# A change to a kernel

A Trainium2 kernel in raw Bass for eight cores. Each change is traced through the code before it is run; then its result is given, and at the end why.

## The inputs

The reference program's inputs, by name, type and shape, before any split over the cores:

~~~text
L0_attn_x: float32 [4, 4096, 1024]
L0_attn_Wqkv_w: float32 [3072, 1024]
L0_attn_Wqkv_b: float32 [3072]
L0_attn_out_w: float32 [1024, 1024]
L0_attn_out_b: float32 [1024]
L0_ffn_wqkv: float32 [2, 1024, 1536]
L0_ffn_q_scale: float32 [2, 64]
L0_ffn_k_scale: float32 [2, 64]
L0_ffn_wo: float32 [2, 512, 1024]
L0_ffn_ln_g: float32 [2, 1024]
L0_ffn_ln_b: float32 [2, 1024]
L0_ffn_w1: float32 [2, 1024, 5460]
L0_ffn_b1: float32 [2, 5460]
L0_ffn_w2: float32 [2, 2730, 1024]
L0_ffn_b2: float32 [2, 1024]
L1_attn_Wq: float32 [1024, 1024]
L1_attn_Wk: float32 [1024, 1024]
L1_attn_Wv: float32 [1024, 1024]
L1_ffn_weight: float32 [1024, 1024]
L1_ffn_gate_w: float32 [8, 1024]
L1_ffn_lora_U: float32 [8, 16, 1024]
L1_ffn_lora_V: float32 [8, 1024, 16]
~~~

## The kernel

This version passes the check below. Parts that the changes do not touch are left out, as marked.

~~~python
import contextlib
import numpy as np
import concourse.bass as bass
import concourse.mybir as mybir
from concourse.bass_utils import run_bass_kernel_spmd
F32 = mybir.dt.float32
BF16 = mybir.dt.bfloat16
AF = mybir.ActivationFunctionType
ALU = mybir.AluOpType
AX = mybir.AxisListType
TIL = 128
NT = 32
# ... lines 13 to 15 left out
D = 1024
NEG = -1.0e30
EPS = 1e-5
XWN = 5
class Sig:
    def __init__(self, sem, name, values):
        self.sem = sem
        self.name = name
        self.values = values
        self.count = 0
    def up(self, event, by=1):
        self.count += by
        self.values[(self.name, event)] = self.count
        return self.sem, by
    def up16(self, event):
        return self.up(event, 16)
    def at(self, event):
        return self.sem, self.values.get((self.name, event), 1)
    def now(self):
        return self.sem, self.count
# ... lines 36 to 39 left out
    def wait_ge(self, sem, value):
        if self.met.get(sem.name, 0) < value:
            self.met[sem.name] = value
            self.engine.wait_ge(sem, value)
def chunks4(lo, hi, w=4):
    return [list(range(j, min(hi, j + w))) for j in range(lo, hi, w)]
# ... lines 46 to 59 stand in the diff
class Program:
    def __init__(self, nc, ctx, values):
        self.nc = nc
        E = ctx.enter_context
        def din(name, shape, dt=F32):
# ... lines 65 to 74 stand in the diff
        self.causalT_d = din("causalT", [TIL, TIL])
        self.fpart_d = din("fpart", [TIL, NT])
        self.mask_base_d = din("mask_base", [TIL, 640])
# ... lines 78 to 85 stand in the diff
        self.w_ffn_qkv_d = din("w_ffn_qkv", [2, D, 1536])
        self.w_ffn_wo_d = din("w_ffn_wo", [2, 512, D])
        self.w_ffn_w1_d = din("w_ffn_w1", [2, D, 5460])
        self.w_ffn_w2_d = din("w_ffn_w2", [2, 2730, D])
# ... lines 90 to 103 left out
        self.x1_d = dint("x1_d", [NTOK, D])
        self.y_d = dint("y_d", [NTOK, D])
# ... lines 106 to 119 stand in the diff
        wv_res = self.wv_res = sb("wv_res", [TIL, 8, D], BF16)
        woT_res = self.woT_res = sb("woT_res", [TIL, 8, D], BF16)
# ... lines 122 to 128 left out
        self.o_tok = sb("o_tok", [TIL, D], BF16)
# ... lines 130 to 132 left out
        self.statm = sb("statm", [TIL, 64], F32)
        self.stati = sb("stati", [TIL, 64], F32)
        a_tile = self.a_tile = sb("a_tile", [TIL, 4, D], BF16)
        self.junk = sb("junk", [TIL, D], F32)
        self.cst = sb("cst", [TIL, 4], F32)
        self.ynorm = sb("ynorm", [TIL, D], F32)
# ... lines 139 to 155 stand in the diff
        def flat(t):
            return t[:].rearrange("p a b -> p (a b)")
        self.v_roll = flat(v_blk).rearrange("p (a b) -> p a b", b=512)
        self.kT_roll = flat(ktok_blk).rearrange("p (a b) -> p a b", b=1024)
        self.qT2 = flat(a_tile)[:, 0:2048].rearrange("p (a b) -> p a b", b=512)
        self.qfb = flat(a_tile)[:, 2048:4096].rearrange("p (a b) -> p a b", b=512)
        xflat = xhT[:].rearrange("p a b c -> p (a b c)")
# ... lines 163 to 170 left out
        self.kraw = flat(kT_blk).bitcast(F32).rearrange("p (a b) -> p a b", b=512)
        self.hT_ring = EXT2[:, 0:2064].rearrange("p (a b) -> p a b", b=1032)
# ... lines 173 to 180 stand in the diff
        self.vprev = a_tile[:, 0, :]
        self.kTprev = a_tile[:, 1, :].rearrange("p (a b) -> p a b", b=TIL)
        self.PS_MM = ps("PS_MM", [TIL, 2, 512], F32)
        self.PS_S = ps("PS_S", [TIL, 1024], F32)
        self.PS_O = ps("PS_O", [TIL, 2, 512], F32)
        self.PS_ST = ps("PS_ST", [TIL, 512], F32)
# ... lines 187 to 193 stand in the diff
            return self.wffn_v[:, qq * 512:(qq + 1) * 512]
        return self.wffn2[:, (qq - 16) * 512:(qq - 15) * 512]
# ... lines 196 to 209 left out
def qk_lo(b):
    return 0 if A_BLOCKS[b][0] >= X1_LO else 8
def parity_heads(g):
    return [2 * k + g % 2 for k in range(4 * (g // 2), 4 * (g // 2) + 4)]
# ... lines 214 to 240 stand in the diff
    w.wait_ge(*S["cast_in"].at("ident"))
    e.dma_start(out=p.frow_b, in_=p.frow_d).then_inc(*S["cast_in"].up16("frow"))
    w.wait_ge(*S["cast_in"].at("frow"))
    e.dma_start(out=p.biasq_b, in_=p.b_qkv_d).then_inc(*S["cast_in"].up16("biasq"))
    w.wait_ge(*S["cast_in"].at("biasq"))
    e.dma_start(out=p.biaso_b, in_=p.b_out_d).then_inc(*S["cast_in"].up16("biaso"))
    for a in range(8):
# ... lines 248 to 255 stand in the diff
            if b or ni >= 10:
                w.wait_ge(*S["projected"].at(("A", b, ni - 2) if ni >= qk_lo(b) + 2
                                             else ("A", b - 1, 14 + ni % 2)))
# ... lines 259 to 269 stand in the diff
            d, part = qq // 3, qq % 3
            e.dma_start(out=p.wffn_rhs(d, part),
                        in_=p.w_ffn_qkv_d[l, d * TIL:(d + 1) * TIL, part * 512:(part + 1) * 512]
                        ).then_inc(*S["wres_in"].up16(("B", l, qq)))
        for c in range(4):
            for nh in range(2):
                e.dma_start(out=p.wo_rhs(c, nh),
                            in_=p.w_ffn_wo_d[l, c * TIL:(c + 1) * TIL, nh * 512:(nh + 1) * 512]
                            ).then_inc(*S["wres_in"].up16(("B", l, "o", c, nh)))
        e.dma_start(out=p.mask_base[:], in_=p.mask_base_d).then_inc(*S["cast_in"].up16(("mask", l)))
        for j in range(Q_LO[l], NT):
            if 15 <= j <= 18:
                if j > 15:
# ... lines 283 to 293 stand in the diff
        e.dma_start(out=p.wv_res[:, a, :], in_=p.w_l1v_d[a * TIL:(a + 1) * TIL, :]).then_inc(*S["wres_in"].up16(("E", a)))
    w.wait_ge(*S["cast_in"].now())
    e.dma_start(out=p.mask_base[:, 0:256], in_=p.m1_base_d).then_inc(*S["cast_in"].up16("m1"))
    e.dma_start(out=p.maskcur[:, 0:256], in_=p.m1_sp_d).then_inc(*S["mask_in"].up16("m1"))
    for b in range(len(E_BLOCKS)):
        for ni in range(16):
            ring = ni % 2
            wd = p.w_l1q_d if ni < 8 else p.w_l1k_d
# ... lines 302 to 317 left out
def sync_program(p, e):
    S, w = p.S, Waiter(e)
# ... lines 320 to 322 left out
    def load_x(j, src, tag):
# ... lines 324 to 326 left out
        e.dma_start(out=p.XW[:, j % XWN, :], in_=src[j * TIL:(j + 1) * TIL, :]
                    ).then_inc(*S["x_in%d" % (j % XWN)].up16((tag, j)))
    def store_x(j, dst, tag, ready):
        w.wait_ge(*ready)
# ... lines 331 to 346 stand in the diff
                if j + XWN < NT:
                    load_x(j + XWN, p.xin, "A")
            else:
                w.wait_ge(*S["dve"].at(("A", b, ii, "norm")))
                w.wait_ge(*S["act_stat"].at(("A", b, "sq", ii)))
                e.dma_start(out=p.XW[:, j % XWN, :], in_=p.xin[(j + XWN) * TIL:(j + XWN + 1) * TIL, :]
                            ).then_inc(*S["x_in%d" % (j % XWN)].up16(("A", j + XWN)))
# ... lines 354 to 361 stand in the diff
        src, kv_lo = (p.x1_d, X1_LO) if l == 0 else (p.xl2_d, 12)
        blocks = ffn_attn_blocks(l)
        for bi, tiles in enumerate(blocks):
# ... lines 365 to 370 left out
            for j in tiles:
# ... lines 372 to 376 left out
                else:
# ... lines 378 to 381 left out
                    e.dma_start(out=p.A2W[:, j % 4, :], in_=src[j * TIL:(j + 1) * TIL, :]
                                ).then_inc(*S["a2_in%d" % (j % 4)].up16(("B", l, j)))
            for j in tiles:
                if j >= Q_LO[l]:
                    w.wait_ge(*S["dve"].at(("B", l, j, "y", 1)))
                    e.dma_start(out=p.y_d[j * TIL:(j + 1) * TIL, :], in_=p.ynorm[:]
# ... lines 388 to 453 stand in the diff
        load_x(j, p.x1_d, "D")
        if j - 4 >= OUT_LO:
            w.wait_ge(*S["dve"].at(("D", j - 4, "y")))
        e.dma_start(out=p.A2W[:, j % 4, :], in_=p.z_d[j * TIL:(j + 1) * TIL, :]
                    ).then_inc(*S["a2_in%d" % (j % 4)].up16(("D", j)))
# ... lines 459 to 480 left out
    for j in range(OUT_LO, NT):
# ... lines 482 to 484 left out
        if j + XWN < NT:
# ... lines 486 to 491 stand in the diff
        last = e.transpose(out, src(c), p.identb[:])
    return last
def pe_program(p, e):
    S, w = p.S, Waiter(e)
# ... lines 496 to 499 left out
    for b, tiles in enumerate(A_BLOCKS):
        nb = len(tiles)
        cols = nb * TIL
        ring = b % 2
        lo = tiles[0] * TIL
        for ii, j in enumerate(tiles):
# ... lines 506 to 518 left out
        for ni in range(qk_lo(b), 16):
# ... lines 520 to 532 left out
        for ii, j in enumerate(tiles):
# ... lines 534 to 548 left out
        for ii, j in enumerate(tiles):
# ... lines 550 to 572 left out
        for ii, j in enumerate(tiles):
# ... lines 574 to 620 left out
def pe_ffn_attn(p, e, w, l):
    S = p.S
    q_lo = Q_LO[l]
    blocks = ffn_attn_blocks(l)
    kv_lo = blocks[0][0]
# ... lines 626 to 634 left out
    for bi, tiles in enumerate(blocks):
        g = 0
        for ii, j in enumerate(tiles):
# ... lines 638 to 656 left out
        for ii, j in enumerate(tiles):
# ... lines 658 to 669 left out
        for ii, j in enumerate(tiles):
# ... lines 671 to 688 left out
            for h in range(8):
# ... lines 690 to 699 left out
                for t5 in range(5):
                    mm = e.matmul(p.PS_O[:, j % 2, h * 64:(h + 1) * 64], p.PT5[:, t5, :],
# ... lines 702 to 710 left out
            for nh in range(2):
                for c in range(4):
                    mm = e.matmul(p.PS_MM[:, nh, :], p.oT2[:, c, :], p.wo_rhs(c, nh), start=(c == 0), stop=(c == 3))
# ... lines 714 to 763 stand in the diff
    w.wait_ge(*S["wres_in"].at(("E", 7)))
    for b, tiles in enumerate(E_BLOCKS):
        nb = len(tiles)
        cols = nb * TIL
        ring = b % 2
        for ii, j in enumerate(tiles):
# ... lines 770 to 776 left out
        for ni in range(16):
# ... lines 778 to 784 left out
            for d in range(8):
                mm = e.matmul(p.PS_MM[:, ni % 2, 0:cols], p.wqk_buf[:, ni % 2, d, :], p.xhT[:, ring, d, 0:cols],
                              start=(d == 0), stop=(d == 7))
            mm.then_inc(*S["projected"].up(("E", b, ni)))
        for ii, j in enumerate(tiles):
            for nh in range(2):
                w.wait_ge(*S["dve"].at(("E", b, "k", 14 + nh) if ii == 0 else ("E", j - 1, "v", nh)))
                for d in range(8):
                    mm = e.matmul(p.PS_MM[:, nh, :], p.xhT[:, ring, d, ii * TIL:(ii + 1) * TIL],
# ... lines 794 to 798 left out
        for ii, j in enumerate(tiles):
# ... lines 800 to 834 left out
    S = p.S
# ... lines 836 to 863 left out
def act_squares(p, e, w, src, col, ready, event):
    S = p.S
    w.wait_ge(*ready)
    w.wait_ge(*S["act_stat"].now())
    e.activation(p.junk[:, 0:src.shape[-1]], src, AF.Square, bias=0.0, scale=1.0,
                 accum_out=p.stat[:, col:col + 1]).then_inc(*S["act_stat"].up(event))
def act_sqrt(p, e, w, sl, event):
    S = p.S
    w.wait_ge(*S["dve"].at(event + ("var",)))
    e.activation(p.stat2[:, sl], p.stat[:, sl], AF.Sqrt, bias=0.0, scale=1.0
                 ).then_inc(*S["act_stat"].up(event + ("std",)))
def act_copy(p, e, out, src, scale=1.0):
    return e.activation(out, src, AF.Identity, bias=0.0, scale=scale)
def act_program(p, e):
    S, w = p.S, Waiter(e)
    w.wait_ge(*S["dve"].at("init"))
    for b, tiles in enumerate(A_BLOCKS):
        nb = len(tiles)
        cols = nb * TIL
        if b:
            w.wait_ge(*S["dve"].at(("A", tiles[0] - 1, "x1") if qk_lo(b - 1) == 0 else ("A", b - 1, 3, "norm")))
        for ii, j in enumerate(tiles):
            act_squares(p, e, w, p.XW[:, j % XWN, :], ii, S["x_in%d" % (j % XWN)].at(("A", j)), ("A", b, "sq", ii))
        act_sqrt(p, e, w, slice(0, nb), ("A", b))
        for ni in range(qk_lo(b), 8):
# ... lines 889 to 921 left out
    for b, tiles in enumerate(D_BLOCKS):
        for ii, j in enumerate(tiles):
            act_squares(p, e, w, p.A2W[:, j % 4, :], ii, S["a2_in%d" % (j % 4)].at(("D", j)), ("D", b, "sq", ii))
        act_sqrt(p, e, w, slice(0, len(tiles)), ("D", b))
# ... lines 926 to 930 left out
def act_ffn_attn(p, e, w, l):
    S = p.S
    q_lo = Q_LO[l]
    blocks = ffn_attn_blocks(l)
    kv_lo = blocks[0][0]
# ... lines 936 to 945 left out
    for bi, tiles in enumerate(blocks):
        nb = len(tiles)
        for ii, j in enumerate(tiles):
# ... lines 949 to 953 left out
        for side in range(2):
# ... lines 955 to 967 left out
        for ii, j in enumerate(tiles):
# ... lines 969 to 979 left out
            if j > q_lo:
                w.wait_ge(*S["xposed"].at(("B", l, j - 1, "o")))
            for h in range(8):
                act_copy(p, e, p.ob2[:, h * 64:(h + 1) * 64], p.PS_O[:, j % 2, h * 64:(h + 1) * 64],
# ... lines 984 to 1007 stand in the diff
        nb = len(tiles)
        cols = nb * TIL
        for ii, j in enumerate(tiles):
# ... lines 1011 to 1014 left out
        for ii, j in enumerate(tiles):
# ... lines 1016 to 1019 left out
        for ni in range(8):
# ... lines 1021 to 1023 left out
        for ii, j in enumerate(tiles):
# ... lines 1025 to 1039 left out
    S = p.S
    for b, tiles in enumerate(F_BLOCKS):
        if b:
            w.wait_ge(*S["dve"].at(("F", tiles[0] - 1, "x4")))
        for ii, j in enumerate(tiles):
            act_squares(p, e, w, p.XW[:, j % XWN, :], ii, S["x_in%d" % (j % XWN)].at(("F", j)), ("F", b, "sq", ii))
        act_sqrt(p, e, w, slice(0, len(tiles)), ("F", b))
        for ii, j in enumerate(tiles):
# ... lines 1048 to 1060 left out
def dve_var(p, e, w, sl, squares, event):
    V = p.S["dve"]
    e.tensor_scalar(p.statm[:, sl], p.stat2[:, sl], 1.0 / D, 0.0, op0=ALU.mult, op1=ALU.add).then_inc(*V.up(None))
    w.wait_ge(*squares)
    e.tensor_scalar(p.stat[:, sl], p.stat[:, sl], 1.0 / D, 0.0, op0=ALU.mult, op1=ALU.add).then_inc(*V.up(None))
    w.wait_ge(*V.now())
    e.tensor_tensor(p.stat2[:, sl], p.statm[:, sl], p.statm[:, sl], op=ALU.mult).then_inc(*V.up(None))
    w.wait_ge(*V.now())
    e.tensor_tensor(p.stat[:, sl], p.stat[:, sl], p.stat2[:, sl], op=ALU.subtract).then_inc(*V.up(None))
    w.wait_ge(*V.now())
    e.tensor_scalar(p.stat[:, sl], p.stat[:, sl], EPS, 0.0, op0=ALU.add, op1=ALU.add).then_inc(*V.up(event + ("var",)))
    w.wait_ge(*p.S["act_stat"].at(event + ("std",)))
    e.reciprocal(p.stati[:, sl], p.stat2[:, sl]).then_inc(*V.up(event + ("inv",)))
    w.wait_ge(*V.now())
def dve_row_sum(p, e, w, src, col):
    V = p.S["dve"]
    e.reduce_sum(p.stat2[:, col:col + 1].unsqueeze(2), src.unsqueeze(1), axis=AX.X).then_inc(*V.up(None))
def dve_two_halves(p, e, w, squares, event):
    V = p.S["dve"]
# ... lines 1080 to 1090 left out
def dve_spread(p, e, dst, event, n=8):
    V = p.S["dve"]
    for h in range((n + 3) // 4):
        c0, c1 = 4 * h, min(4 * h + 4, n)
        e.tensor_copy(dst(h), p.PS_T[:, c0 * TIL:c1 * TIL].rearrange("p (a b) -> p a b", b=TIL)
                      ).then_inc(*V.up(event))
def dve_program(p, e):
# ... lines 1098 to 1105 stand in the diff
    w.wait_ge(*S["const_in"].at("causalT"))
    for b, tiles in enumerate(A_BLOCKS):
        nb = len(tiles)
        cols = nb * TIL
        ring = b % 2
        for ii, j in enumerate(tiles):
# ... lines 1112 to 1115 left out
        for ii, j in enumerate(tiles):
            e.tensor_scalar(p.a_tile[:, ii, :], p.XW[:, j % XWN, :], p.statm[:, ii:ii + 1], p.stati[:, ii:ii + 1],
                            op0=ALU.subtract, op1=ALU.mult).then_inc(*V.up(("A", b, ii, "norm")))
        for ii, j in enumerate(tiles):
            w.wait_ge(*S["xposed"].at(("A", b, ii, "x")))
            dve_spread(p, e, lambda h: p.xhT[:, ring, 4 * h:4 * h + 4, ii * TIL:(ii + 1) * TIL], ("A", b, ii, "xhT"))
        for ni in range(8, 16):
# ... lines 1123 to 1127 left out
        for ii, j in enumerate(tiles):
# ... lines 1129 to 1141 left out
        for ii, j in enumerate(tiles):
# ... lines 1143 to 1169 left out
    for b, tiles in enumerate(D_BLOCKS):
        for ii, j in enumerate(tiles):
# ... lines 1172 to 1174 left out
        dve_var(p, e, w, slice(0, len(tiles)), S["act_stat"].at(("D", b, "sq", len(tiles) - 1)), ("D", b))
        for ii, j in enumerate(tiles):
# ... lines 1177 to 1187 left out
def dve_ffn_attn(p, e, w, l):
    S, V = p.S, p.S["dve"]
# ... lines 1190 to 1195 stand in the diff
            w.wait_ge(*S["x_in%d" % (j % XWN)].at(("B", l, j)))
            dve_row_sum(p, e, w, p.XW[:, j % XWN, :], 0)
# ... lines 1198 to 1212 left out
    for bi, tiles in enumerate(blocks):
        nb = len(tiles)
# ... lines 1215 to 1220 left out
        for ii, j in enumerate(tiles):
# ... lines 1222 to 1227 left out
        for side in range(2):
# ... lines 1229 to 1260 left out
        for ii, j in enumerate(tiles):
# ... lines 1262 to 1265 left out
        for ii, j in enumerate(tiles):
# ... lines 1267 to 1297 left out
            for nh in range(2):
                w.wait_ge(*S["outproj"].at(("B", l, j, nh)))
                c = slice(nh * 512, (nh + 1) * 512)
                e.scalar_tensor_tensor(p.ynorm[:, c], p.PS_MM[:, nh, :], p.fpart[:, j:j + 1], p.A2W[:, j % 4, c],
                                       op0=ALU.mult, op1=ALU.add).then_inc(*V.up(("B", l, j, "y", nh)))
# ... lines 1303 to 1348 stand in the diff
        nb = len(tiles)
        ring = b % 2
        for ii, j in enumerate(tiles):
            w.wait_ge(*S["x_in%d" % (j % XWN)].at(("E", j)))
# ... lines 1353 to 1355 left out
        for ii, j in enumerate(tiles):
# ... lines 1357 to 1362 left out
        for ni in range(8, 16):
# ... lines 1364 to 1367 left out
        for ii, j in enumerate(tiles):
# ... lines 1369 to 1372 left out
        for ii, j in enumerate(tiles):
# ... lines 1374 to 1409 left out
    S, V = p.S, p.S["dve"]
    for b, tiles in enumerate(F_BLOCKS):
        for ii, j in enumerate(tiles):
# ... lines 1413 to 1415 left out
        dve_var(p, e, w, slice(0, len(tiles)), S["act_stat"].at(("F", b, "sq", len(tiles) - 1)), ("F", b))
        for ii, j in enumerate(tiles):
# ... lines 1418 to 1465 left out
    values = {}
# ... lines 1467 to 1470 left out
    half = np.arange(0, 64, 2, dtype=np.float64)
# ... lines 1472 to 1484 left out
    return np.concatenate([Aq, Bq, Ak, Bk], axis=1).astype(np.float32)
# ... lines 1486 to 1530 left out
def _host_weights(i):
# ... lines 1532 to 1540 left out
    b1a = np.zeros((2, TIL, 22), np.float32)
    b1g = np.zeros((2, TIL, 22), np.float32)
    for cc in range(22):
# ... lines 1544 to 1546 left out
    return dict(
# ... lines 1548 to 1551 left out
        w_ffn_qkv=np.ascontiguousarray(np.asarray(i["L0_ffn_wqkv"], np.float32)),
        w_ffn_wo=np.ascontiguousarray(np.asarray(i["L0_ffn_wo"], np.float32)),
# ... lines 1554 to 1563 stand in the diff
        w_l1_k=np.ascontiguousarray(np.asarray(i["L1_attn_Wk"], np.float32)),
        w_l1_v=np.ascontiguousarray(np.asarray(i["L1_attn_Wv"], np.float32)),
# ... lines 1566 to 1572 left out
def kernel(**inputs):
# ... lines 1574 to 1580 left out
    res = run_bass_kernel_spmd(nc, in_maps, core_ids=list(range(8)))
# ... lines 1582 to 1587 left out
~~~

## The check

Each version is built for the chip and then run in the instruction-level simulator with its race detector on. The run must end, and the outputs must be finite and agree with the reference within bounds. A version can fail by a data race, a semaphore race, a deadlock, NaN or inf, wrong values, a read of memory that it has not written, or a refusal by the build. The simulator fills memory that was never written with NaN and refuses most reads of bytes that still belong to an earlier tile.

## Change 1, to the kernel above

~~~diff
--- before.py
+++ after.py
@@ -46,14 +46,17 @@
 SIGNALS = (
     "xposed", "projected", "scored", "attended", "stated", "outproj",
     "act_evicted", "act_stat", "act_gate",
+    "pool_rstd",
     "dve",
     "x_in0", "x_in1", "x_in2", "x_in3", "x_in4",
     "a2_in0", "a2_in1", "a2_in2", "a2_in3",
     "x_out0", "x_out1", "x_out2", "x_out3", "x_out4",
-    "y_out", "z_out0", "z_out1", "z_out2", "z_out3",
-    "const_in", "cast_in", "table_in", "mask_in", "scale_in",
-    "wqk_in0", "wqk_in1", "wa_in0", "wa_in1", "wg_in0", "wg_in1", "w2_in0", "w2_in1",
-    "wres_in", "stage_in0", "stage_in1", "stage_out0", "stage_out1",
+    "y_out",
+    "const_in", "cast_in", "table_in", "mask_in",
+    "wqk_in0", "wqk_in1", "wres_in",
+    "w1_in0", "w1_in1", "w1_in2", "w1_in3", "w1_in4", "w1_in5", "w2_in",
+    "hs_in0", "hs_in1", "res_in0", "res_in1", "res_in2", "res_in3",
+    "res_out0", "res_out1", "res_out2", "res_out3", "ffn_const_in",
     "result_out0", "result_out1",
     "stage_end",
 )
@@ -65,10 +68,6 @@
             return nc.dram_tensor(name, shape, dt, kind="ExternalInput").ap()
         def dint(name, shape, dt=F32):
             return nc.dram_tensor(name, shape, dt, kind="Internal").ap()
-        def sb(name, shape, dt):
-            return E(nc.sbuf_tensor(name, shape, dt))
-        def ps(name, shape, dt):
-            return E(nc.psum_tensor(name, shape, dt))
         self.xin = din("xin", [NTOK, D])
         self.frow_d = din("frow", [1, NTOK])
         self.ident_d = din("ident", [TIL, TIL])
@@ -78,8 +77,8 @@
         self.mask_sp_d = din("mask_sp", [4, TIL, 640])
         self.tab4_d = din("tab4", [NT, TIL, 256])
         self.qs4_d = din("qs4", [2, TIL, 4, 64])
-        self.gam_d = din("gam", [2, TIL, D])
-        self.bet_d = din("bet", [2, TIL, D])
+        self.gam_d = din("gam", [2, TIL, 8])
+        self.bet_d = din("bet", [2, TIL, 8])
         self.b1a_d = din("b1a", [2, TIL, 22])
         self.b1g_d = din("b1g", [2, TIL, 22])
         self.b2_d = din("b2", [2, 1, D])
@@ -106,14 +105,48 @@
         self.xl2_d = dint("xl2_d", [NTOK, D])
         self.z_d = dint("z_d", [NTOK, D])
         self.x2_d = dint("x2_d", [NTOK, D])
-        self.w1_st = dint("w1_st", [2, D, 5460], BF16)
-        self.w2_st = dint("w2_st", [2, 2730, D], BF16)
+        self.identb = E(nc.sbuf_tensor("identb_s", [TIL, TIL], BF16))
+        self.fpart = E(nc.sbuf_tensor("fpart_s", [TIL, NT], F32))
+        with contextlib.ExitStack() as scope:
+            self.ffn_tensors(scope.enter_context)
+        with contextlib.ExitStack() as scope:
+            self.other_tensors(scope.enter_context)
+        self.S = {n: Sig(E(nc.semaphore(n)), n, values) for n in SIGNALS}
+    def ffn_tensors(self, E):
+        nc = self.nc
+        self.w1 = E(nc.sbuf_tensor("w1", [TIL, 8, 5460], BF16))
+        self.w2 = E(nc.sbuf_tensor("w2", [TIL, 22, D], BF16))
+        self.hT = E(nc.sbuf_tensor("hT", [TIL, 2, 8, 512], BF16))
+        self.pT = E(nc.sbuf_tensor("pT", [TIL, 22, 512], BF16))
+        self.hs = E(nc.sbuf_tensor("hs", [TIL, 2, D], F32))
+        self.xn = E(nc.sbuf_tensor("xn", [TIL, 4, D], BF16))
+        self.res = E(nc.sbuf_tensor("res", [TIL, 4, D], F32))
+        self.gelu = E(nc.sbuf_tensor("gelu", [TIL, 2, 512], F32))
+        self.gam_c = E(nc.sbuf_tensor("gam_c", [TIL, 8], F32))
+        self.bet_c = E(nc.sbuf_tensor("bet_c", [TIL, 8], F32))
+        self.b1a_c = E(nc.sbuf_tensor("b1a_c", [TIL, 22], F32))
+        self.b1g_c = E(nc.sbuf_tensor("b1g_c", [TIL, 22], F32))
+        self.b2_r = E(nc.sbuf_tensor("b2_r", [1, D], BF16))
+        self.ones_r = E(nc.sbuf_tensor("ones_r", [1, TIL], BF16))
+        self.bnst = E(nc.sbuf_tensor("bnst", [TIL, 4, 2, 6], F32))
+        self.mv = E(nc.sbuf_tensor("mv", [TIL, 4, 2], F32))
+        self.minus_half = E(nc.sbuf_tensor("minus_half", [TIL, 1], F32))
+        self.rstd = E(nc.sbuf_tensor("rstd", [TIL, 4], F32))
+        self.PS_A = E(nc.psum_tensor("PS_A", [TIL, 2, 512], F32))
+        self.PS_G = E(nc.psum_tensor("PS_G", [TIL, 2, 512], F32))
+        self.PS_P = E(nc.psum_tensor("PS_P", [TIL, 3, 512], F32))
+        self.PS_X = E(nc.psum_tensor("PS_X", [TIL, 2, 512], BF16))
+    def other_tensors(self, E):
+        nc = self.nc
+        def sb(name, shape, dt):
+            return E(nc.sbuf_tensor(name, shape, dt))
+        def ps(name, shape, dt):
+            return E(nc.psum_tensor(name, shape, dt))
         self.XW = sb("XW", [TIL, XWN, D], F32)
         SMB = sb("SMB", [TIL, NTOK + 4 * D], BF16)
         self.frow_b = SMB[0:1, 0:NTOK]
         self.biasq_b = SMB[0:1, NTOK:NTOK + 3 * D]
         self.biaso_b = SMB[0:1, NTOK + 3 * D:NTOK + 4 * D]
-        self.identb = sb("identb_s", [TIL, TIL], BF16)
         self.causalT = sb("causalT_s", [TIL, TIL], F32)
         xhT = self.xhT = sb("xhT", [TIL, 2, 8, 512], BF16)
         wqk_buf = self.wqk_buf = sb("wqk_buf", [TIL, 2, 8, TIL], BF16)
@@ -139,17 +172,9 @@
         self.A2W = sb("A2W", [TIL, 4, D], F32)
         PTA = sb("PTA", [TIL, 11264], BF16)
         EXT2 = sb("EXT2", [TIL, 4096], BF16)
-        self.w1a_buf = wqk_buf
-        self.w1g_buf = sb("w1g_buf", [TIL, 2, 8, TIL], BF16)
-        self.w2_buf = sb("w2_buf", [TIL, 2, 512], BF16)
         self.mask_base = sb("mask_base_s", [TIL, 640], BF16)
         self.maskcur = sb("maskcur", [TIL, 640], BF16)
         self.qs4 = sb("qs4_s", [TIL, 4, 64], F32)
-        self.gam_cur = sb("gam_cur", [TIL, D], BF16)
-        self.bet_cur = sb("bet_cur", [TIL, D], BF16)
-        self.b1a_col = sb("b1a_col", [TIL, 22], F32)
-        self.b1g_col = sb("b1g_col", [TIL, 22], F32)
-        self.fpart = sb("fpart_s", [TIL, NT], F32)
         self.U_buf = wqk_buf[:, 0, :, :]
         self.V_buf = v_blk[:, 0, :]
         self.gw_buf = wqk_buf[:, 1, :, 0:8]
@@ -173,8 +198,6 @@
         self.PT5 = EXT2[:, 2064:2704].rearrange("p (a b) -> p a b", b=TIL)
         self.ob2 = EXT2[:, 2704:3216]
         self.oT2 = EXT2[:, 3216:3728].rearrange("p (a b) -> p a b", b=TIL)
-        self.pT_g = PTA[:, 0:11264].rearrange("p (a b) -> p a b", b=512)
-        self.hTf = xflat[:, 0:4096].rearrange("p (a b) -> p a b", b=512)
         self.wffn_v = flat(wv_res)
         self.wffn2 = flat(woT_res)
         self.kT1 = flat(v_blk).rearrange("p (a b) -> p a b", b=512)
@@ -187,7 +210,6 @@
         self.PS_T = ps("PS_T", [TIL, 1024], BF16)
         self.quad = [self.PS_MM[:, 0, :], self.PS_MM[:, 1, :],
                      self.PS_S[:, 0:512], self.PS_S[:, 512:1024]]
-        self.S = {n: Sig(E(nc.semaphore(n)), n, values) for n in SIGNALS}
     def wffn_rhs(self, d, part):
         qq = d * 3 + part
         if qq < 16:
@@ -214,27 +236,14 @@
 A_BLOCKS = chunks4(0, NT)
 def ffn_attn_blocks(l):
     return chunks4(X1_LO if l == 0 else 12, NT)
+def ffn_width(cc):
+    return min(TIL, 2730 - cc * TIL)
 def ffn_blocks(l):
-    return chunks4(Q_LO[l], NT)
+    return chunks4(Q_LO[l], NT) if l == 0 else chunks4(15, 23) + chunks4(23, NT, 3)
 Q_LO = (12, OUT_LO)
 D_BLOCKS = chunks4(OUT_LO, NT)
 E_BLOCKS = chunks4(OUT_LO, NT)
 F_BLOCKS = chunks4(OUT_LO, NT)
-def staging(p):
-    out = []
-    for l in range(2):
-        for a in range(8):
-            for part in range(6):
-                s = slice(part * 910, (part + 1) * 910)
-                buf = p.w1g_buf[:, len(out) % 2, :, :].rearrange("p a b -> p (a b)")[:, 0:910]
-                r = slice(a * TIL, (a + 1) * TIL)
-                out.append((p.w_ffn_w1_d[l, r, s], buf, p.w1_st[l, r, s]))
-        for a in range(22):
-            w = 42 if a == 21 else TIL
-            buf = p.w1g_buf[:, len(out) % 2, :, :].rearrange("p a b -> p (a b)")[0:w, 0:1024]
-            r = slice(a * TIL, a * TIL + w)
-            out.append((p.w_ffn_w2_d[l, r, :], buf, p.w2_st[l, r, :]))
-    return out
 def pool_program(p, e):
     S, w = p.S, Waiter(e)
     e.dma_start(out=p.identb[:], in_=p.ident_d).then_inc(*S["cast_in"].up16("ident"))
@@ -248,8 +257,6 @@
         r = slice(a * TIL, (a + 1) * TIL)
         e.dma_start(out=p.wv_res[:, a, :], in_=p.w_qkvT_d[r, 2 * D:3 * D]).then_inc(*S["wres_in"].up16(("A", "v", a)))
         e.dma_start(out=p.woT_res[:, a, :], in_=p.w_outT_d[r, :]).then_inc(*S["wres_in"].up16(("A", "o", a)))
-    pieces = staging(p)
-    n = 0
     for b in range(len(A_BLOCKS)):
         for ni in range(qk_lo(b), 16):
             ring = ni % 2
@@ -259,11 +266,6 @@
             e.dma_start(out=p.wqk_buf[:, ring, :, :],
                         in_=p.w_qkvT_d[:, ni * TIL:(ni + 1) * TIL].rearrange("(a p) b -> p a b", p=TIL)
                         ).then_inc(*S["wqk_in%d" % ring].up16(("A", b, ni)))
-            for src, buf, _ in pieces[n:n + (2 if ni % 3 == 0 else 1)]:
-                if n >= 2:
-                    w.wait_ge(*S["stage_out%d" % (n % 2)].at(n - 2))
-                e.dma_start(out=buf, in_=src).then_inc(*S["stage_in%d" % (n % 2)].up16(n))
-                n += 1
     stage_end(p, w, e, 1)
     for l in range(2):
         for qq in range(24):
@@ -283,11 +285,25 @@
                     w.wait_ge(*S["dve"].at(("B", l, j - 1, "masked", 7)))
                 e.dma_start(out=p.maskcur[:], in_=p.mask_sp_d[j - 15]).then_inc(*S["mask_in"].up16((l, j)))
         stage_end(p, w, e, 2 + 2 * l)
-        e.dma_start(out=p.gam_cur[:], in_=p.gam_d[l]).then_inc(*S["scale_in"].up16(("gam", l)))
-        w.wait_ge(*S["scale_in"].at(("gam", l)))
-        e.dma_start(out=p.bet_cur[:], in_=p.bet_d[l]).then_inc(*S["scale_in"].up16(("bet", l)))
-        w.wait_ge(*S["scale_in"].at(("bet", l)))
-        e.dma_start(out=p.biaso_b, in_=p.b2_d[l]).then_inc(*S["scale_in"].up16(("b2", l)))
+        e.dma_start(out=p.b2_r[:], in_=p.b2_d[l]).then_inc(*S["cast_in"].up16(("b2", l)))
+        for k in range(6):
+            for side in range(2):
+                c0 = k * 512
+                c1 = min(c0 + 512, 2730)
+                e.dma_start(out=p.w1[:, :, side * 2730 + c0:side * 2730 + c1],
+                            in_=p.w_ffn_w1_d[l, :, side * 2730 + c0:side * 2730 + c1]
+                            .rearrange("(a p) n -> p a n", p=TIL)).then_inc(*S["w1_in%d" % k].up16(("C", l, k)))
+        e.dma_start(out=p.w2[:, 0:21, :], in_=p.w_ffn_w2_d[l, 0:21 * TIL, :].rearrange("(a p) n -> p a n", p=TIL)
+                    ).then_inc(*S["w2_in"].up16(None))
+        e.dma_start(out=p.w2[0:42, 21, :], in_=p.w_ffn_w2_d[l, 21 * TIL:2730, :]
+                    ).then_inc(*S["w2_in"].up16(("C", l)))
+        e.memset(p.minus_half[:], -0.5).then_inc(*S["pool_rstd"].up(("C", l)))
+        w.wait_ge(*S["pool_rstd"].at(("C", l)))
+        for tiles in ffn_blocks(l):
+            for ti, j in enumerate(tiles):
+                w.wait_ge(*S["dve"].at(("C", l, j, "var")))
+                e.tensor_tensor(p.rstd[:, ti:ti + 1], p.mv[:, ti, 1:2], p.minus_half[:], op=ALU.pow
+                                ).then_inc(*S["pool_rstd"].up(("C", l, j)))
         stage_end(p, w, e, 3 + 2 * l)
     stage_end(p, w, e, 6)
     for a in range(8):
@@ -331,16 +347,9 @@
         e.dma_start(out=dst[j * TIL:(j + 1) * TIL, :], in_=p.XW[:, j % XWN, :]
                     ).then_inc(*S["x_out%d" % (j % XWN)].up16((tag, j)))
     loaded = set()
-    pieces = staging(p)
-    n = 0
     for j in range(XWN):
         load_x(j, p.xin, "A")
     for b, tiles in enumerate(A_BLOCKS):
-        for ni in range(qk_lo(b), 16):
-            for _, buf, dst in pieces[n:n + (2 if ni % 3 == 0 else 1)]:
-                w.wait_ge(*S["stage_in%d" % (n % 2)].at(n))
-                e.dma_start(out=dst, in_=buf).then_inc(*S["stage_out%d" % (n % 2)].up16(n))
-                n += 1
         for ii, j in enumerate(tiles):
             if j >= X1_LO:
                 store_x(j, p.x1_d, "A", S["dve"].at(("A", j, "x1")))
@@ -354,8 +363,6 @@
                 loaded.add(("A", j + XWN))
     for k in range(XWN):
         w.wait_ge(*S["x_out%d" % k].now())
-    w.wait_ge(*S["stage_out0"].now())
-    w.wait_ge(*S["stage_out1"].now())
     stage_end(p, w, e, 1)
     for l in range(2):
         e.dma_start(out=p.qs4[:], in_=p.qs4_d[l]).then_inc(*S["const_in"].up16(("qs4", l)))
@@ -388,66 +395,7 @@
                                 ).then_inc(*S["y_out"].up16((l, j)))
         w.wait_ge(*S["y_out"].now())
         stage_end(p, w, e, 2 + 2 * l)
-        e.dma_start(out=p.b1a_col[:], in_=p.b1a_d[l]).then_inc(*S["const_in"].up16(("b1a", l)))
-        w.wait_ge(*S["const_in"].at(("b1a", l)))
-        e.dma_start(out=p.b1g_col[:], in_=p.b1g_d[l]).then_inc(*S["const_in"].up16(("b1g", l)))
-        out_d = p.xl2_d if l == 0 else p.z_d
-        q_lo = Q_LO[l]
-        blocks = ffn_blocks(l)
-        for bi, tiles in enumerate(blocks):
-            for ii, j in enumerate(tiles):
-                if j - XWN >= q_lo:
-                    jo = j - XWN
-                    w.wait_ge(*S["dve"].at(("C", l, (jo - q_lo) // 4, 1, (jo - q_lo) % 4, "out")))
-                    if jo + 1 < NT:
-                        w.wait_ge(*S["a2_in%d" % ((jo + 1 - q_lo) % 4)].at(("C", l, jo + 1)))
-                e.dma_start(out=p.XW[:, j % XWN, :], in_=p.y_d[j * TIL:(j + 1) * TIL, :]
-                            ).then_inc(*S["x_in%d" % (j % XWN)].up16(("C", l, j)))
-            for ii, j in enumerate(tiles):
-                w.wait_ge(*S["x_in%d" % (j % XWN)].at(("C", l, j)))
-                if j > q_lo:
-                    w.wait_ge(*S["x_in%d" % ((j - 1) % XWN)].at(("C", l, j - 1)))
-                if bi:
-                    w.wait_ge(*S["z_out%d" % ii].at((l, j - 4)))
-                got = S["a2_in%d" % ii]
-                e.dma_start(out=p.A2W[:, ii, 0:512], in_=p.XW[:, j % XWN, 0:512]
-                            ).then_inc(*got.up16(("C", l, j, 0)))
-                if j == q_lo:
-                    e.dma_start(out=p.A2W[0:1, ii, 512:1024], in_=p.XW[0:1, j % XWN, 512:1024]
-                                ).then_inc(*got.up16(("C", l, j, 1)))
-                else:
-                    e.dma_start(out=p.A2W[0:1, ii, 512:1024], in_=p.XW[127:128, (j - 1) % XWN, 512:1024]
-                                ).then_inc(*got.up16(("C", l, j, 1)))
-                e.dma_start(out=p.A2W[1:128, ii, 512:1024], in_=p.XW[0:127, j % XWN, 512:1024]
-                            ).then_inc(*got.up16(("C", l, j)))
-            for cc in range(22):
-                wd = 42 if cc == 21 else TIL
-                k = cc % 2
-                if bi or cc >= 2:
-                    w.wait_ge(*S["projected"].at(("C", l, bi, cc - 2) if cc >= 2 else ("C", l, bi - 1, 20 + cc)))
-                e.dma_start(out=p.w1a_buf[:, k, :, 0:wd],
-                            in_=p.w1_st[l, :, cc * TIL:cc * TIL + wd].rearrange("(a p) b -> p a b", p=TIL)
-                            ).then_inc(*S["wa_in%d" % k].up16(("C", l, bi, cc)))
-                c2 = 2730 + cc * TIL
-                e.dma_start(out=p.w1g_buf[:, k, :, 0:wd],
-                            in_=p.w1_st[l, :, c2:c2 + wd].rearrange("(a p) b -> p a b", p=TIL)
-                            ).then_inc(*S["wg_in%d" % k].up16(("C", l, bi, cc)))
-            for half in range(2):
-                for cc in range(22):
-                    wd = 42 if cc == 21 else TIL
-                    k = cc % 2
-                    i = half * 22 + cc
-                    if bi or i >= 2:
-                        w.wait_ge(*S["outproj"].at(("C", l, bi, i - 2) if i >= 2 else ("C", l, bi - 1, 42 + i)))
-                    e.dma_start(out=p.w2_buf[0:wd, k, :],
-                                in_=p.w2_st[l, cc * TIL:cc * TIL + wd, half * 512:(half + 1) * 512]
-                                ).then_inc(*S["w2_in%d" % k].up16(("C", l, bi, i)))
-            for ii, j in enumerate(tiles):
-                w.wait_ge(*S["dve"].at(("C", l, bi, 1, ii, "out")))
-                e.dma_start(out=out_d[j * TIL:(j + 1) * TIL, :], in_=p.A2W[:, ii, :]
-                            ).then_inc(*S["z_out%d" % ii].up16((l, j)))
-        for k in range(4):
-            w.wait_ge(*S["z_out%d" % k].now())
+        sync_ffn(p, e, w, l)
         stage_end(p, w, e, 3 + 2 * l)
     loaded.clear()
     def load_d(j):
@@ -486,6 +434,48 @@
             load_x(j + XWN, p.z_d, "F")
     for k in range(XWN):
         w.wait_ge(*S["x_out%d" % k].now())
+def sync_ffn(p, e, w, l):
+    S = p.S
+    blocks = ffn_blocks(l)
+    e.dma_start(out=p.gam_c[:], in_=p.gam_d[l]).then_inc(*S["ffn_const_in"].up16(None))
+    e.dma_start(out=p.bet_c[:], in_=p.bet_d[l]).then_inc(*S["ffn_const_in"].up16(None))
+    e.dma_start(out=p.b1a_c[:], in_=p.b1a_d[l]).then_inc(*S["ffn_const_in"].up16(None))
+    e.dma_start(out=p.b1g_c[:], in_=p.b1g_d[l]).then_inc(*S["ffn_const_in"].up16(("C", l)))
+    out_d = p.xl2_d if l == 0 else p.z_d
+    def load_shifted(j):
+        k = j % 2
+        if j - 2 >= Q_LO[l]:
+            w.wait_ge(*S["dve"].at(("C", l, j - 2, "xn")))
+        r = j * TIL
+        got = S["hs_in%d" % k]
+        e.dma_start(out=p.hs[:, k, 0:512], in_=p.y_d[r:r + TIL, 0:512]).then_inc(*got.up16(None))
+        if j == 12:
+            e.dma_start(out=p.hs[0:1, k, 512:D], in_=p.y_d[r:r + 1, 512:D]).then_inc(*got.up16(None))
+            e.dma_start(out=p.hs[1:TIL, k, 512:D], in_=p.y_d[r:r + TIL - 1, 512:D]
+                        ).then_inc(*got.up16(("C", l, j)))
+        else:
+            e.dma_start(out=p.hs[:, k, 512:D], in_=p.y_d[r - 1:r + TIL - 1, 512:D]).then_inc(*got.up16(("C", l, j)))
+    def load_residual(bi):
+        for ti, j in enumerate(blocks[bi]):
+            if bi:
+                w.wait_ge(*S["res_out%d" % ti].now())
+            e.dma_start(out=p.res[:, ti, :], in_=p.y_d[j * TIL:(j + 1) * TIL, :]
+                        ).then_inc(*S["res_in%d" % ti].up16(("C", l, j)))
+    for j in blocks[0]:
+        load_shifted(j)
+    load_residual(0)
+    for bi, tiles in enumerate(blocks):
+        if bi + 1 < len(blocks):
+            for j in blocks[bi + 1]:
+                load_shifted(j)
+        for ti, j in enumerate(tiles):
+            w.wait_ge(*S["dve"].at(("C", l, j, "out")))
+            e.dma_start(out=out_d[j * TIL:(j + 1) * TIL, :], in_=p.res[:, ti, :]
+                        ).then_inc(*S["res_out%d" % ti].up16(("C", l, j)))
+        if bi + 1 < len(blocks):
+            load_residual(bi + 1)
+    for ti in range(4):
+        w.wait_ge(*S["res_out%d" % ti].now())
 def pe_transposes(p, e, src, n):
     for c in range(n):
         out = p.PS_T[:, c * TIL:(c + 1) * TIL]
@@ -714,50 +704,56 @@
                 mm.then_inc(*S["outproj"].up(("B", l, j, nh)))
 def pe_ffn(p, e, w, l):
     S = p.S
-    w.wait_ge(*S["scale_in"].at(("b2", l)))
-    for bi, tiles in enumerate(ffn_blocks(l)):
-        nb = len(tiles)
-        cols = nb * TIL
-        for ii, j in enumerate(tiles):
-            w.wait_ge(*S["dve"].at(("C", l, j, "h")))
-            if ii:
-                w.wait_ge(*S["dve"].at(("C", l, j - 1, "hT")))
-            pe_transposes(p, e, lambda c: p.o_tok[:, c * TIL:(c + 1) * TIL], 8
-                          ).then_inc(*S["xposed"].up(("C", l, j)))
-        w.wait_ge(*S["dve"].at(("C", l, tiles[-1], "hT")))
-        if bi:
-            for ti in range(4):
-                w.wait_ge(*S["dve"].at(("C", l, bi - 1, 1, ti, "out")))
+    blocks = ffn_blocks(l)
+    def transposes(bi, g):
+        for ti, j in enumerate(blocks[bi]):
+            w.wait_ge(*S["dve"].at(("C", l, j, "xn")))
+        if (bi, g) != (0, 0):
+            w.wait_ge(*S["dve"].at(("C", l, bi, "hT", g - 1) if g else ("C", l, bi - 1, "hT", 3)))
+        for half in range(2):
+            c = 2 * g + half
+            for ti in range(len(blocks[bi])):
+                mm = e.transpose(p.PS_X[:, half, ti * TIL:(ti + 1) * TIL], p.xn[:, ti, c * TIL:(c + 1) * TIL],
+                                 p.identb[:])
+        mm.then_inc(*S["xposed"].up(("C", l, bi, g)))
+    for g in range(4):
+        transposes(0, g)
+    w.wait_ge(*S["cast_in"].at(("b2", l)))
+    unit = 0
+    for bi, tiles in enumerate(blocks):
+        cols = len(tiles) * TIL
+        hT = p.hT[:, bi % 2, :, 0:cols]
+        w.wait_ge(*S["dve"].at(("C", l, bi, "hT", 3)))
         for cc in range(22):
-            wd = 42 if cc == 21 else TIL
-            k = cc % 2
+            wd, k = ffn_width(cc), cc % 2
+            w.wait_ge(*S["w1_in%d" % (cc // 4)].at(("C", l, cc // 4)))
             if cc >= 2:
                 w.wait_ge(*S["dve"].at(("C", l, bi, "p", cc - 2)))
-            w.wait_ge(*S["wa_in%d" % k].at(("C", l, bi, cc)))
-            w.wait_ge(*S["wg_in%d" % k].at(("C", l, bi, cc)))
-            for d in range(8):
-                e.matmul(p.quad[2 + k][0:wd, 0:cols], p.w1g_buf[:, k, d, 0:wd], p.hTf[:, d, 0:cols],
-                         start=(d == 0), stop=(d == 7))
-                mm = e.matmul(p.quad[k][0:wd, 0:cols], p.w1a_buf[:, k, d, 0:wd], p.hTf[:, d, 0:cols],
-                              start=(d == 0), stop=(d == 7))
+            elif bi:
+                w.wait_ge(*S["dve"].at(("C", l, bi - 1, "p", 20 + cc)))
+            for out, c0 in ((p.PS_G, 2730 + cc * TIL), (p.PS_A, cc * TIL)):
+                for d in range(8):
+                    mm = e.matmul(out[0:wd, k, 0:cols], p.w1[:, d, c0:c0 + wd], hT[:, d, :],
+                                  start=(d == 0), stop=(d == 7))
             mm.then_inc(*S["projected"].up(("C", l, bi, cc)))
-        for half in range(2):
-            for cc in range(22):
-                wd = 42 if cc == 21 else TIL
-                k = cc % 2
-                i = half * 22 + cc
-                w.wait_ge(*S["w2_in%d" % k].at(("C", l, bi, i)))
-                if half == 0:
-                    w.wait_ge(*S["dve"].at(("C", l, bi, "p", cc if cc else 21)))
-                for ti in range(nb):
-                    if half == 1 and cc == 0:
-                        w.wait_ge(*S["dve"].at(("C", l, bi, 0, ti, "out")))
-                    mm = e.matmul(p.quad[ti], p.pT_g[0:wd, cc, ti * TIL:(ti + 1) * TIL], p.w2_buf[0:wd, k, :],
-                                  start=(cc == 0), stop=False)
-                mm.then_inc(*S["outproj"].up(("C", l, bi, i)))
-            for ti, j in enumerate(tiles):
-                e.matmul(p.quad[ti], p.frow_b[:, j * TIL:(j + 1) * TIL], p.biaso_b[:, half * 512:(half + 1) * 512],
-                         start=False, stop=True).then_inc(*S["outproj"].up(("C", l, bi, "b", half, ti)))
+            if bi + 1 < len(blocks) and cc >= 18:
+                transposes(bi + 1, cc - 18)
+        w.wait_ge(*S["w2_in"].at(("C", l)))
+        for ti, j in enumerate(tiles):
+            for half in range(2):
+                out = p.PS_P[:, unit % 3, :]
+                if unit >= 3:
+                    w.wait_ge(*S["dve"].at(("C", l, "unit", unit - 3)))
+                cols2 = slice(half * 512, (half + 1) * 512)
+                for cc in range(22):
+                    wd = ffn_width(cc)
+                    if unit % 8 == 0 or cc == 21:
+                        w.wait_ge(*S["dve"].at(("C", l, bi, "p", cc)))
+                    e.matmul(out, p.pT[0:wd, cc, ti * TIL:(ti + 1) * TIL], p.w2[0:wd, cc, cols2],
+                             start=(cc == 0), stop=False)
+                e.matmul(out, p.ones_r[:], p.b2_r[:, cols2], start=False, stop=True
+                         ).then_inc(*S["outproj"].up(("C", l, "unit", unit)))
+                unit += 1
 def pe_l1_attn(p, e, w):
     S = p.S
     prev = None
@@ -984,24 +980,17 @@
                          p.stati[:, 40 + h:41 + h]).then_inc(*S["act_evicted"].up(("B", l, j, "o", h)))
 def act_ffn(p, e, w, l):
     S = p.S
-    w.wait_ge(*S["const_in"].at(("b1g", l)))
-    for bi, tiles in enumerate(ffn_blocks(l)):
-        nb = len(tiles)
-        cols = nb * TIL
-        if bi:
-            w.wait_ge(*S["dve"].at(("C", l, bi - 1, "p", 21)))
-        for ii, j in enumerate(tiles):
-            act_squares(p, e, w, p.A2W[:, ii, :], ii, S["a2_in%d" % ii].at(("C", l, j)), ("C", l, bi, "sq", ii))
-        act_sqrt(p, e, w, slice(0, nb), ("C", l, bi))
+    blocks = ffn_blocks(l)
+    w.wait_ge(*S["ffn_const_in"].at(("C", l)))
+    for bi, tiles in enumerate(blocks):
+        cols = len(tiles) * TIL
         for cc in range(22):
-            wd = 42 if cc == 21 else TIL
+            wd, k = ffn_width(cc), cc % 2
             w.wait_ge(*S["projected"].at(("C", l, bi, cc)))
-            if cc:
-                w.wait_ge(*S["dve"].at(("C", l, bi, "p", cc - 1)))
-            else:
-                w.wait_ge(*S["dve"].at(("C", l, tiles[-1], "h")))
-            e.activation(p.junk[0:wd, 0:cols], p.quad[2 + cc % 2][0:wd, 0:cols], AF.Gelu,
-                         bias=p.b1g_col[0:wd, cc:cc + 1], scale=1.0).then_inc(*S["act_gate"].up(("C", l, bi, cc)))
+            if bi or cc >= 2:
+                w.wait_ge(*S["dve"].at(("C", l, bi, "p", cc - 2) if cc >= 2 else ("C", l, bi - 1, "p", 20 + cc)))
+            e.activation(p.gelu[0:wd, k, 0:cols], p.PS_G[0:wd, k, 0:cols], AF.Gelu,
+                         bias=p.b1g_c[0:wd, cc:cc + 1], scale=1.0).then_inc(*S["act_gate"].up(("C", l, bi, cc)))
 def act_l1_attn(p, e, w):
     S = p.S
     for b, tiles in enumerate(E_BLOCKS):
@@ -1098,8 +1087,6 @@
     S, w = p.S, Waiter(e)
     V = S["dve"]
     e.memset(p.cst[:, 0:1], 0.125)
-    e.memset(p.hT_ring[:, 0, :], 0.0)
-    e.memset(p.hT_ring[:, 1, :], 0.0)
     e.memset(p.state_acc[:], 0.0)
     e.memset(p.state_sb[:], 0.0).then_inc(*V.up("init"))
     w.wait_ge(*V.now())
@@ -1190,6 +1177,12 @@
     q_lo = Q_LO[l]
     blocks = ffn_attn_blocks(l)
     kv_lo = blocks[0][0]
+    for j in range(q_lo - 4, kv_lo):
+        e.memset(p.kT_roll[:, :, (j % 8) * TIL:(j % 8 + 1) * TIL], 0.0)
+        e.memset(p.v_roll[:, j % 8, :], 0.0)
+    e.memset(p.hT_ring[:, 0, :], 0.0)
+    e.memset(p.hT_ring[:, 1, :], 0.0).then_inc(*V.up(None))
+    w.wait_ge(*V.now())
     w.wait_ge(*S["const_in"].at(("qs4", l)))
     def prep(j):
         if l == 0:
@@ -1303,46 +1296,67 @@
         w.wait_ge(*V.now())
 def dve_ffn(p, e, w, l):
     S, V = p.S, p.S["dve"]
-    w.wait_ge(*S["const_in"].at(("b1g", l)))
-    w.wait_ge(*S["scale_in"].at(("b2", l)))
-    for bi, tiles in enumerate(ffn_blocks(l)):
-        nb = len(tiles)
-        cols = nb * TIL
-        for ii, j in enumerate(tiles):
-            w.wait_ge(*S["a2_in%d" % ii].at(("C", l, j)))
-            dve_row_sum(p, e, w, p.A2W[:, ii, :], ii)
+    blocks = ffn_blocks(l)
+    e.memset(p.ones_r[:], 1.0).then_inc(*V.up(None))
+    w.wait_ge(*S["ffn_const_in"].at(("C", l)))
+    def statistics(j, ti):
+        w.wait_ge(*S["hs_in%d" % (j % 2)].at(("C", l, j)))
+        for half in range(2):
+            e.bn_stats(p.bnst[:, ti, half, :], p.hs[:, j % 2, half * 512:(half + 1) * 512]).then_inc(*V.up(None))
         w.wait_ge(*V.now())
-        dve_var(p, e, w, slice(0, nb), S["act_stat"].at(("C", l, bi, "sq", nb - 1)), ("C", l, bi))
-        for ii, j in enumerate(tiles):
-            w.wait_ge(*V.now())
-            e.tensor_scalar(p.junk[:], p.A2W[:, ii, :], p.statm[:, ii:ii + 1], p.stati[:, ii:ii + 1],
-                            op0=ALU.subtract, op1=ALU.mult).then_inc(*V.up(None))
-            w.wait_ge(*V.now())
-            e.tensor_tensor(p.junk[:], p.junk[:], p.gam_cur[:], op=ALU.mult).then_inc(*V.up(None))
-            w.wait_ge(*V.now())
-            if ii:
-                w.wait_ge(*S["xposed"].at(("C", l, j - 1)))
-            e.tensor_tensor(p.o_tok[:], p.junk[:], p.bet_cur[:], op=ALU.add).then_inc(*V.up(("C", l, j, "h")))
-            w.wait_ge(*S["xposed"].at(("C", l, j)))
-            dve_spread(p, e, lambda h: p.hTf[:, 4 * h:4 * h + 4, ii * TIL:(ii + 1) * TIL], ("C", l, j, "hT"))
+        e.bn_aggr(p.mv[:, ti, :], p.bnst[:, ti, :, :]).then_inc(*V.up(None))
+        w.wait_ge(*V.now())
+        e.tensor_scalar(p.mv[:, ti, 1:2], p.mv[:, ti, 1:2], EPS, 0.0, op0=ALU.add, op1=ALU.add
+                        ).then_inc(*V.up(("C", l, j, "var")))
+    def normalise(j, ti):
+        w.wait_ge(*S["pool_rstd"].at(("C", l, j)))
+        e.tensor_scalar(p.xn[:, ti, :], p.hs[:, j % 2, :], p.mv[:, ti, 0:1], p.rstd[:, ti:ti + 1],
+                        op0=ALU.subtract, op1=ALU.mult).then_inc(*V.up(("C", l, j, "xn")))
+    def spread(bi, g):
+        cols = len(blocks[bi]) * TIL
+        w.wait_ge(*S["xposed"].at(("C", l, bi, g)))
+        for half in range(2):
+            c = 2 * g + half
+            e.tensor_scalar(p.hT[:, bi % 2, c, 0:cols], p.PS_X[:, half, 0:cols], p.gam_c[:, c:c + 1],
+                            p.bet_c[:, c:c + 1], op0=ALU.mult, op1=ALU.add).then_inc(*V.up(("C", l, bi, "hT", g)))
+    def prepare(bi, step):
+        if bi < len(blocks) and step < 3 * len(blocks[bi]):
+            ti = step // 3
+            if step % 3 == 0:
+                statistics(blocks[bi][ti], ti)
+            elif step % 3 == 2:
+                normalise(blocks[bi][ti], ti)
+    for step in range(12):
+        prepare(0, step)
+    for g in range(4):
+        spread(0, g)
+    unit = 0
+    for bi, tiles in enumerate(blocks):
+        cols = len(tiles) * TIL
         for cc in range(22):
-            wd = 42 if cc == 21 else TIL
+            wd, k = ffn_width(cc), cc % 2
             w.wait_ge(*S["act_gate"].at(("C", l, bi, cc)))
-            e.scalar_tensor_tensor(p.pT_g[0:wd, cc, 0:cols], p.quad[cc % 2][0:wd, 0:cols],
-                                   p.b1a_col[0:wd, cc:cc + 1], p.junk[0:wd, 0:cols], op0=ALU.add, op1=ALU.mult
+            w.wait_ge(*S["projected"].at(("C", l, bi, cc)))
+            e.scalar_tensor_tensor(p.pT[0:wd, cc, 0:cols], p.PS_A[0:wd, k, 0:cols], p.b1a_c[0:wd, cc:cc + 1],
+                                   p.gelu[0:wd, k, 0:cols], op0=ALU.add, op1=ALU.mult
                                    ).then_inc(*V.up(("C", l, bi, "p", cc)))
-        for half in range(2):
-            for ti, j in enumerate(tiles):
-                w.wait_ge(*S["outproj"].at(("C", l, bi, "b", half, ti)))
-                w.wait_ge(*S["act_stat"].at(("C", l, bi, "sq", ti)))
+            prepare(bi + 1, cc)
+            if bi + 1 < len(blocks) and cc >= 18:
+                spread(bi + 1, cc - 18)
+        for ti, j in enumerate(tiles):
+            w.wait_ge(*S["res_in%d" % ti].at(("C", l, j)))
+            for half in range(2):
+                w.wait_ge(*S["outproj"].at(("C", l, "unit", unit)))
                 c = slice(half * 512, (half + 1) * 512)
-                e.scalar_tensor_tensor(p.A2W[:, ti, c], p.quad[ti], p.fpart[:, j:j + 1], p.XW[:, j % XWN, c],
-                                       op0=ALU.mult, op1=ALU.add).then_inc(*V.up(("C", l, bi, half, ti, "out")))
-        w.wait_ge(*V.now())
+                e.scalar_tensor_tensor(p.res[:, ti, c], p.PS_P[:, unit % 3, :], p.fpart[:, j:j + 1], p.res[:, ti, c],
+                                       op0=ALU.mult, op1=ALU.add).then_inc(*V.up(("C", l, "unit", unit)))
+                V.up(("C", l, j, "out"), 0)
+                unit += 1
 def dve_l1_attn(p, e, w):
     S, V = p.S, p.S["dve"]
     w.wait_ge(*S["cast_in"].at("m1"))
     w.wait_ge(*S["mask_in"].at("m1"))
+    e.memset(p.cst[:, 0:1], 0.125)
     e.memset(p.a_tile[:, 0:2, :], 0.0).then_inc(*V.up("no_prev"))
     w.wait_ge(*V.now())
     for b, tiles in enumerate(E_BLOCKS):
@@ -1554,10 +1568,8 @@
         w_ffn_w1=np.ascontiguousarray(np.asarray(i["L0_ffn_w1"], np.float32)),
         w_ffn_w2=np.ascontiguousarray(np.asarray(i["L0_ffn_w2"], np.float32)),
         qs4=qs4,
-        gam=np.ascontiguousarray(np.tile(
-            np.asarray(i["L0_ffn_ln_g"], np.float32)[:, None, :], (1, TIL, 1))),
-        bet=np.ascontiguousarray(np.tile(
-            np.asarray(i["L0_ffn_ln_b"], np.float32)[:, None, :], (1, TIL, 1))),
+        gam=np.ascontiguousarray(np.asarray(i["L0_ffn_ln_g"], np.float32).reshape(2, 8, TIL).transpose(0, 2, 1)),
+        bet=np.ascontiguousarray(np.asarray(i["L0_ffn_ln_b"], np.float32).reshape(2, 8, TIL).transpose(0, 2, 1)),
         b1a=b1a, b1g=b1g,
         b2=np.asarray(i["L0_ffn_b2"], np.float32).reshape(2, 1, D),
         w_l1_q=np.ascontiguousarray(np.asarray(i["L1_attn_Wq"], np.float32)),
~~~

### Trace

1. The diff in order.
- SIGNALS: staging, z and scale names removed; `pool_rstd`, `w1_in*`, `w2_in`, `hs_in*`, `res_*`, `ffn_const_in` added.
- Program: bf16 DRAM staging dropped; `identb` and `fpart` stay outside; FFN and other tensors take two scopes over the same addresses.
- `ffn_blocks`: layer 1 becomes 15–18, 19–22, 23–25, 26–28, 29–31.
- Pool: staging removed; weights loaded directly; rstd by `pow`.
- Sync: `sync_ffn` uses `hs` (2 slots) and `res` (4 slots).
- PE: transposes through `PS_X`, up projection in `PS_A`/`PS_G`, down projection in three `PS_P` banks.
- ACT: Gelu into `gelu`, 2 slots.
- DVE: bn statistics, spread, product, output; `hT_ring` memsets moved into `dve_ffn_attn`, and `cst` memset again in `dve_l1_attn`.
- Host: `gam`/`bet` reshaped to columns.

2. Does the FFN scope fit? Bytes per partition: w1 87360, w2 45056, hT 16384, pT 22528, hs 8192, xn 8192, res 16384, gelu 4096: 208192. gam and bet 64, b1a and b1g 176, b2_r 2048, ones_r 256, bnst 192, mv 32, minus_half 4, rstd 16: 210980. With identb 256 and fpart 128 it is 211364. The Trainium skill's SBUF page gives about 208 KiB usable. It fits by about 1,400 bytes. PSUM: 2 + 2 + 3 + 1 = 8 banks, all of them.

3. Aliasing over the two scopes: constants in the other scope are destroyed by the FFN. `qs4` and `mask_base` are reloaded per layer, `hT_ring` is memset per layer, and `cst` is memset again in `dve_l1_attn`. Uses of `cst` or `kT_roll` elsewhere lie in left-out lines. The `stage_end` body is also left out, so the stage boundary is not judged here.

4. Does `hs` get overwritten early? `load_shifted(j)` waits for `xn` of j-2, which is the last read of that slot. For layer 0, j=12 and 13 need nothing; 14 waits for xn 12. The last DMA's count on `hs_in` covers all DMAs of that tile, and the next load into that slot starts only after the consumer. Layer 1's j=15 reads the last row of tile 14, which layer 0 wrote in `y_d`. The old code substituted the tile's own row there; both are finite stand-ins at the left edge.

5. rstd: DVE adds EPS to `mv[:, ti, 1:2]` and signals `var`; Pool waits, computes `pow` into `rstd`, and signals; `normalise` waits. All operands are SBUF, legal for GpSimd. `minus_half` is waited on after its memset. The next block's `bn_aggr` into the same `mv` column follows `normalise`, which waited for Pool's read. Closed.

6. Transposes and spread: `transposes(bi, g)` waits for every `xn` of the block and for the preceding spread of `PS_X`. At g=0 of the next block it waits for `hT` 3 of the present one. The DVE reads after `xposed`. Deadlock check at cc=18: PE needs p 16, issues the projection and then transposes g=0; DVE emits p 18 and then spreads g=0. At cc=19 PE needs p 17 and hT 0, already behind it. No cycle. `prepare` finishes 12 steps by cc=11, before cc=18.

7. Up projection: bank k of `PS_A` and `PS_G` is refilled at cc after p(cc-2); that product waited for `act_gate`, so Gelu had read `PS_G`, and read `PS_A` itself. For cc 0 and 1 of later blocks the wait names p 20 and 21 of the block before. Gelu slot k is freed by the same waits. Weight chunk cc//4 covers columns up to 512 wide: cc=21 uses chunk 5, columns 2688–2729. Closed.

8. `pT` overwritten in the next block: DVE reaches p 0 of block bi+1 after all outputs of bi, whose `outproj` waits cover every reader. Closed. `PS_P` rotates by `unit % 3` with a wait on unit-3, and `res` slots are reloaded after `res_out`. Closed.

9. Is `pT` written before the down projection reads it? The guard is `if unit % 8 == 0 or cc == 21:` followed by the wait on `("C", l, bi, "p", cc)`. Layer 0, tiles 12–31 in fours: each block has 8 units and starts at 0, 8, 16, 24, 32. The guard fires at each start, for each cc.

10. Layer 1: sizes 4, 4, 3, 3, 3 give 8, 8, 6, 6, 6 units, and `unit = 0` only at the start of the layer. Blocks start at units 0, 8, 16, 22, 28. 22 % 8 = 6 and 28 % 8 = 4, so the first unit of blocks 3 and 4 waits only at cc=21. Which `pT` columns are then unprotected? During the projection PE waits at cc for p(cc-2), so after cc=21 it has seen p 19. Columns 0–19 are covered; column 20 is in question.

11. Block 3 (26–28): a next block exists, so at cc=21 PE runs `transposes(4, 3)`, which waits for `hT` of g=2. DVE issues that spread at cc=20, after p 20, on the same counting semaphore; reaching that count includes p 20's increment. Column 20 is covered by accident of the transposes.

12. Block 4 (29–31) is the last: `if bi + 1 < len(blocks) and cc >= 18` is false. PE's last dve wait is p 19. Next come `w2_in`, already met, and the wait on unit 25, an output of block 3 and therefore earlier on DVE. PE then issues matmuls cc=0..19 and, at cc=20, reads `p.pT[0:wd, 20, 0:128]` with no wait. The p 21 wait is issued only one matmul later. Nothing on PE covers p 20.

13. Does another path order it? The writer of column 20 waits for `act_gate` and `projected` of cc=20; those order PE's projection before DVE, the other direction. PE has no wait on ACT here. The 16 cc=21 matmuls and 20 down matmuls give time, but that is not an order; the Trainium overview says engines run in parallel and synchronize only through semaphores. Waiter cannot hide a stronger wait, since it only skips values already met.

14. Weighing: space is tight but adds up, and the ring buffers close. The unguarded access is SBUF `pT` column 20, layer 1, tiles 29–31, unit 28: a DVE write and a PE read with no ordering. With the race detector on, it should be reported whatever the timing; the values might well be right. The forecast is a data race there.

Verdict before the run: it fails with a data race (chance of passing: 7 in 100).

### Result

The version failed with a data race.

~~~text
RaceCondition: Single-core race (core 0)
READ(pT) without proper synchronization with prior op WRITE(pT) which is DVE instruction #3456, but this READ is only synchronized with DVE instructions through #3455.
Prior Instruction I-31179 : DVE TensorScalarPtr out=[dt.bfloat16@pT_set+10240:[[11264, 128], [1, 384]]] in=[dt.float32@PS_A_set:[[1024, 128], [1, 384]], dt.float32@b1a_c_set+20:[[22, 128], [1, 1]], dt.float32@gelu_set:[[1024, 128], [1, 384]]] op0=AluOpType.add reverse0=False op1=AluOpType.mult reverse1=False apply_transpose=False is_tensor_scalar_addr=False is_scalar_tensor_tensor=True is_tensor_tensor_scan=False negate_second_output=False  update:S[dve]++1
Current Instruction I-18782 :  PE Matmult out=[dt.float32@PS_P_set+512:[[1536, 128], [1, 512]]] in=[dt.bfloat16@w2_set+20480:[[22528, 128], [1, 512]], dt.bfloat16@pT_set+10240:[[11264, 128], [1, 128]]] start_tensor_calc=False stop_tensor_calc=False tile_size=(128, 128) tile_position=(0, 0) 
~~~

## Trying a fix

Steps 10 and 12 found this fault. The message's write is DVE's product into `pT` at +10240 elements, column 20 of 512 each, over 384 columns, so a three-tile block; PE's read of the same column has `w2` at +20480, cc=20. The write is #3456, PE is ordered only through #3455. A wait at each block's first unit is needed.

~~~diff
--- before.py
+++ after.py
@@ -748,5 +748,5 @@
                 for cc in range(22):
                     wd = ffn_width(cc)
-                    if unit % 8 == 0 or cc == 21:
+                    if (ti == 0 and half == 0) or cc == 21:
                         w.wait_ge(*S["dve"].at(("C", l, bi, "p", cc)))
                     e.matmul(out, p.pT[0:wd, cc, ti * TIL:(ti + 1) * TIL], p.w2[0:wd, cc, cols2],
~~~

Every block now waits for each `pT` column before its first unit reads it, whatever the number of units before it, so unit 28 waits for p 20 at cc=20. DVE's products need only projections that PE has already issued, so no cycle arises. No tile, count or signal changes. What remains is a second fault behind the first, in later stages or across the two scopes, where left-out lines hide the `stage_end` body and uses of `cst`. Chance of passing: 83 in 100.

The patched version passed the check.

The pass bears out the cause: the read is now ordered in the simulator, and the patched version was not run on a chip. The patch cures the fault; the kept `or cc == 21` adds no order after a block's first unit, as `Waiter` skips a value already met. The forecast's "need only projections" is false: each product also waits for `S["act_gate"]`, itself behind the projection, so no cycle follows. The try's "A wait at each block's first unit is needed" says too much: only layer 1's last block lacked the order, since block 3 had it from `transposes(4, 3)`. Nothing of the change is given up, and no other printed guard needs mending.

## Why change 1 failed

The deciding rule is that one engine's read of what another engine writes needs, with no barrier between, a wait that covers the write. The Trainium overview says that engines synchronize only through semaphores and calls unsynced access a real hazard. Before the change, `cc if cc else 21` made PE wait for the block's last product ahead of its first down matmul, in each block whatever its size. On a chip the order would rest on timing alone; not run.

The trace in hindsight. The forecast before the run was right, by the reported cause. Steps 10 to 12 decided it and hold, step 11 included: block 3 is covered by the wait in `transposes(4, 3)`. The matmul counts of step 13 hold as well.

The space sum of 211364 bytes in step 2 recounts correctly, and the build accepted it. Step 3 left `stage_end` and the other uses of `cst` and `kT_roll` open as left-out lines; the failing run did not settle them, but the patched version, which shares that code, raised no complaint there in the simulator.

To carry over. When a change makes block sizes unequal, check every guard written as a modulus of a running unit counter against each block's real first unit, and check the last block apart, where waits that came with preparing the next block are gone.
